# A change to a kernel

A Trainium2 kernel in raw Bass. Each change is traced through the code before it is run; then its result is given, and at the end why.

## The inputs

The reference program's inputs, by name, type and shape:

~~~text
x: float32 [4, 512, 512]
ctx_2048: float32 [4, 64, 512]
mask_BxSxS2_ff0: float32 [4, 512, 64]
g_xattn: float32 [2]
g_ffn: float32 [2]
L0_xattn_wq: float32 [512, 2048]
L0_xattn_wk: float32 [512, 512]
L0_xattn_wv: float32 [512, 512]
L0_xattn_wo: float32 [2048, 512]
L0_xattn_wk_ctx: float32 [512, 512]
L0_xattn_wv_ctx: float32 [512, 512]
L0_xattn_q_norm_w: float32 [128]
L0_xattn_k_norm_w: float32 [128]
L0_ffn_gate_w: float32 [16, 512]
L0_ffn_w_gate: float32 [16, 512, 352]
L0_ffn_w_up: float32 [16, 512, 352]
L0_ffn_w_down: float32 [16, 352, 512]
L0_ffn_sw_gate: float32 [512, 704]
L0_ffn_sw_up: float32 [512, 704]
L0_ffn_sw_down: float32 [704, 512]
L1_xattn_wq: float32 [512, 512]
L1_xattn_bq: float32 [512]
L1_xattn_wk: float32 [512, 512]
L1_xattn_bk: float32 [512]
L1_xattn_wv: float32 [512, 512]
L1_xattn_bv: float32 [512]
L1_xattn_wo: float32 [512, 512]
L1_xattn_bo: float32 [512]
L1_ffn_w1: float32 [2048, 512]
L1_ffn_g1: float32 [512]
L1_ffn_w2: float32 [2048, 512]
L1_ffn_g2: float32 [512]
L1_ffn_w3: float32 [512, 2048]
L1_ffn_g3: float32 [2048]
~~~

## The kernel

This version passes the check below. Parts that the changes do not touch are left out, as marked.

~~~python
from contextlib import ExitStack
import numpy as np
import concourse.bass as bass
from concourse import mybir
F32 = mybir.dt.float32
F32R = mybir.dt.float32r
BF16 = mybir.dt.bfloat16
F16 = mybir.dt.float16
I32 = mybir.dt.int32
ALU = mybir.AluOpType
ACT = mybir.ActivationFunctionType
AX = mybir.AxisListType
P = 128
B = 4
L = 512
D = 512
KD = D // P
NT = B * L // P
BT = L // P
T = 64
HD = 128
KVH = 4
GH = 4
KEYS = T + L
E = 16
TOPK = 4
I = 352
IS = 704
CAP = 256
EXPERT_TILES = -(-I // P)
H1 = 16
D1 = D // H1
F1 = 2048
# ... lines 34 to 36 left out
BIG = 1536.0
ROUND = 12582912.0 + 0x6600
def low_half(ap):
    return ap.bitcast(F16).rearrange("p (n two) -> p n two", two=2)[:, :, 0]
class Chain:
    def __init__(self, eng, sem):
        self.eng, self.sem, self.before, self.count = eng, sem, 0, 0
    def base(self, before):
        self.before, self.count = before, 0
    def link(self, ins):
        self.count += 1
        ins.then_inc(self.sem, 1)
    def order(self):
        self.eng.wait_ge(self.sem, self.before + self.count)
class Scope:
    def __init__(self, nc, ctx, stage):
        self.nc, self.ctx, self.stage, self.sems = nc, ctx, stage, []
        ctx.callback(self.clear)
    def clear(self):
        self.nc.clear_and_free_semaphores(self.sems)
        self.nc.all_engine_barrier()
    def sb(self, name, shape, dt=F32):
        return self.ctx.enter_context(self.nc.sbuf_tensor(f"{self.stage}_{name}", shape, dt))
    def ps(self, name, shape, dt=F32):
        return self.ctx.enter_context(self.nc.psum_tensor(f"{self.stage}_{name}", shape, dt))
    def sem(self, name):
        self.sems.append(self.nc.alloc_semaphore(f"{self.stage}_{name}"))
        return self.sems[-1]
# ... lines 65 to 70 left out
def attention0_stage(nc, x, ident, tri, gates, xT, x_in, ctx_in, wq_in, wk_in, wv_in, wo_in, wkc_in, wvc_in, qw_in, kw_in, g_xattn, g_ffn,
# ... lines 72 to 95 left out
    NH = GH + 1
# ... lines 97 to 159 left out
    def keys(t):
        return T + P * (t % BT + 1)
    def par(t):
        return t // BT % 2
    with ExitStack() as ctx:
        s_ = Scope(nc, ctx, "a0")
        raw = s_.sb("raw", [P, KD, 512])
        whi = s_.sb("whi", [P, 2, KD, 512], F32R)
        wlo = s_.sb("wlo", [P, 2, KD, 512], F32R)
# ... lines 169 to 171 left out
        sw = {n: s_.sb(f"sin_{n}", [P, BT, 2, HD // 2]) for n in "qk"}
# ... lines 173 to 185 left out
        sq = s_.sb("sq", [P, NH, HD])
# ... lines 187 to 192 left out
        ssc, msc, src = (s_.sb(n, [P, 2, KVH]) for n in ("ssc", "msc", "src"))
# ... lines 194 to 201 left out
        ctx_raw = qa[:].rearrange("p u h d -> p (u h d)")[:, 0:2 * D].rearrange("p (t d) -> p t d", t=2)
        wkv = pw[:].rearrange("p u n -> p (u n)").rearrange("p (k a n) -> p k a n", k=KD, a=2)
        even, odd = (pr[u][:].rearrange("p h n -> p (h n)") for u in range(2))
        ctxT = [home.rearrange("p (k n) -> p k n", k=KD) for home in (even[:, 0:D], tern[:].rearrange("p u n -> p (u n)").bitcast(F32))]
# ... lines 206 to 212 left out
        S = s_.ps("S", [P, 4, 512])
        TR = s_.ps("TR", [P, 2, 512])
        A = s_.ps("A", [P, 2, 512])
        ctx_loaded, tab_loaded, raw_loaded = s_.sem("ctx_loaded"), s_.sem("tab_loaded"), s_.sem("raw_loaded")
# ... lines 217 to 221 left out
        x_loaded = [s_.sem(f"x_loaded{b}") for b in range(B)]
# ... lines 223 to 241 left out
        SPLIT = KEYS // 2
# ... lines 243 to 628 left out
                        sem, count = {"P": (pT_ready, turn(before[2])), "T": (qT_ready, tile), "K": (kT_ready, tile),
                                      "Z": (ctx_copied, tile), "R": (xT_ready, tile), "H": (ck_copied, tile)}[before[0]]
# ... lines 631 to 745 left out
def ffn0_front_stage(nc, x, ident, tri, gates, gate_in, consts, sg_in, su_in, sd_in, ex_raw, ex_loaded, ex_weights,
                     xn_dram, y_dram, ids, slot_weight, xg, gathered):
    IT = [P] * 5 + [IS - 5 * P]
    AT = [sum(IT[:j]) for j in range(len(IT))]
    NI = len(IT)
    R0 = IT[0]
    NE = NT * E
    RING = 4
    NS = CAP // P
# ... lines 755 to 757 left out
    with ExitStack() as ctx:
        s = Scope(nc, ctx, "m")
        gh, gl, uh, ul = (ctx.enter_context(nc.sbuf_tensor(f"m_{q}", [P, KD, IS], F32R, side="right"))
                          for q in ("gh", "gl", "uh", "ul"))
        dh, dl = (s.sb(q, [R0, NI, D], F32R) for q in ("dh", "dl"))
        with ExitStack() as early:
            landing = early.enter_context(nc.sbuf_tensor("m_landing", [P, 2, NI * L], F32))
        midh, midl = (s.sb(q, [P, NI, L], F32R) for q in ("midh", "midl"))
        raw = [landing[:, z, 0:KD * IS].rearrange("p (k n) -> p k n", k=KD) for z in range(2)]
# ... lines 767 to 769 left out
        sil, mid = (s.sb(q, [P, 2, L]) for q in ("sil", "mid"))
# ... lines 771 to 780 left out
        lg, pm, mask, rank, valid, part, pos, eq, tmp, wgt = (s.sb(q, [P, NT, E]) for q in (
            "lg", "pm", "mask", "rank", "valid", "part", "pos", "eq", "tmp", "wgt"))
        half = lg
# ... lines 784 to 789 left out
        ones = s.sb("ones", [P, NE])
        red, inv = s.sb("red", [P, NT]), s.sb("inv", [P, NT])
# ... lines 792 to 800 left out
        DN = s.ps("DN", [P, 2, 512])
        LG = s.ps("LG", [P, 512])
        R = s.ps("R", [P, 512])
        w_loaded = [[s.sem(f"w_loaded{j}{k}") for k in range(KD)] for j in range(2)]
# ... lines 805 to 810 left out
        turned, copied, gw_turned, gw_ready, lg_ready = (s.sem(q) for q in ("turned", "copied", "gw_turned", "gw_ready", "lg_ready"))
        x_hi, x_lo, gu_full, silu_done, mid_done, mid_hi, mid_lo, dn_full, x_done = (s.sem(q) for q in (
            "x_hi", "x_lo", "gu_full", "silu_done", "mid_done", "mid_hi", "mid_lo", "dn_full", "x_done"))
# ... lines 814 to 854 left out
            def _(pool):
                pool.wait_ge(half_ready, 1)
                for i in range(NT):
                    pool.wait_ge(var_ready, i + 1)
                    pool.tensor_tensor(rstd[:, i % 2], veps[:, i % 2], mhalf[:], ALU.pow).then_inc(rstd_ready, 1)
                for r in range(RING):
                    pool.wait_ge(stored[r], 16 * NT // RING)
                pool.wait_ge(ids_ready, 1)
                for e in range(2):
                    for t in range(NS):
                        pool.indirect_dma_start(out=xg[:, e, t], out_offset=None, in_=xn_dram,
                                                in_offset=bass.IndirectOffsetOnAxis(ap=ids[:, NS * e + t:NS * e + t + 1], axis=0)).then_inc(gathered[e], 16)
# ... lines 867 to 1000 left out
                def step(ins):
                    c.link(ins)
                    c.order()
# ... lines 1004 to 1190 left out
    return (side[:, 0:gu].rearrange("p (k n) -> p k n", k=KD), side[:, gu:2 * gu].rearrange("p (k n) -> p k n", k=KD),
            side[:, 2 * gu:2 * gu + EXPERT_TILES * D].rearrange("p (k n) -> p k n", k=EXPERT_TILES))
def load_expert(sp, raw, loaded, e, wg_in, wu_in, wd_in):
    g, up, d = expert_parts(raw)
    for dst, src in ((g, wg_in), (up, wu_in)):
        sp.dma_start(dst, src[bass.ds(e, 1)].rearrange("o (k p) n -> p (o k) n", p=P)).then_inc(loaded, 16)
    wd = wd_in[bass.ds(e, 1)].rearrange("o i n -> (o i) n")
# ... lines 1198 to 1204 stand in the diff
    GU = KD * I
    FULL = 2 * GU + (NI - 1) * D
    TAIL = IT[-1][1]
# ... lines 1208 to 1225 stand in the diff
        dn_full, dn_copied = s.sem("dn_full"), s.sem("dn_copied")
        def pieces(j):
            if j < 2:
                return [(slice(0, P), slice(j * GU, (j + 1) * GU))]
            return [(slice(0, P), slice(2 * GU, FULL)), (slice(0, TAIL), slice(FULL, FULL + D))]
        with nc.Block() as block:
            @block.sync
            def _(sp):
                for e in range(2, E):
                    sp.wait_ge(gu_lo, 2 * (e - 1))
# ... lines 1236 to 1241 stand in the diff
                    return bass.IndirectOffsetOnAxis(ap=ids[:, NS * e + t:NS * e + t + 1], axis=0)
                def gather(e):
                    pool.wait_ge(x_turned, e - 1)
                    for t in range(NS):
                        pool.indirect_dma_start(out=xg[:, e % 2, t], out_offset=None, in_=xn_dram,
                                                in_offset=slots(e, t)).then_inc(gathered[e % 2], 16)
# ... lines 1248 to 1253 left out
                def add(e):
                    if e > 0:
                        pool.wait_ge(added, 16 * NS * e)
                    for t in range(NS):
                        pool.wait_ge(dn_copied, NS * e + t + 1)
                        pool.indirect_dma_start(out=y_dram, out_offset=slots(e, t), in_=eo[:, e % 2, t], in_offset=None,
                                                compute_op=ALU.add).then_inc(added, 16)
                split_lo(0)
                for e in range(E):
                    if e + 2 < E:
                        gather(e + 2)
                    if e + 1 < E:
# ... lines 1266 to 1271 stand in the diff
                def turn(e):
                    pe.wait_ge(gathered[e % 2], 16 * NS * (e // 2 + 1))
                    if e >= 1:
                        pe.wait_ge(x_lo, e)
                    for t in range(NS):
# ... lines 1277 to 1282 stand in the diff
                    gh, uh, dh = expert_parts(whi[u])
                    gl, ul, dl = expert_parts(wlo[u])
                    pe.wait_ge(x_lo, e + 1)
                    for t, (i0, rows) in enumerate(IT):
                        n = NI * e + t
                        if n >= 2:
                            pe.wait_ge(mid_done, n - 1)
                        for side, (wh, wl) in enumerate(((gh, gl), (uh, ul))):
                            if t == 0:
                                pe.wait_ge(gu_lo, 2 * e + side + 1)
                            for k in range(KD):
# ... lines 1294 to 1299 stand in the diff
                    for t in range(NS):
                        if e >= 1:
                            pe.wait_ge(dn_copied, NS * (e - 1) + t + 1)
                        for k, (i0, rows) in enumerate(IT):
                            if t == 0:
                                pe.wait_ge(mid_lo, NI * e + k + 1)
                            tok = slice(t * P, (t + 1) * P)
# ... lines 1307 to 1314 stand in the diff
                        if e >= 2:
                            act.wait_ge(dn_full, NS * (e - 1))
                    for q, cs in pieces(j):
                        last = act.activation(whi[e % 2][q, cs], raw[q, e % 2, cs], ACT.Copy)
                    last.then_inc(whi_ready, 1)
                def split_x(e):
# ... lines 1321 to 1333 left out
                for e in range(E):
                    for t, (i0, rows) in enumerate(IT):
                        n = NI * e + t
                        act.wait_ge(gu_full, n + 1)
                        if n >= 2:
                            act.wait_ge(mid_done, n - 1)
                        act.activation(sil[0:rows, n % 2], GUP[0:rows, n % 2, 0], ACT.Silu).then_inc(silu_done, 1)
                        act.wait_ge(mid_done, n + 1)
                        if t == 0 and e >= 2:
                            act.wait_ge(dn_full, NS * (e - 1))
# ... lines 1344 to 1352 stand in the diff
                    ve.wait_ge(x_hi, e + 1)
                    for t in range(NS):
                        tok = slice(t * P, (t + 1) * P)
                        last = ve.tensor_tensor(xgl[:, e % 2, :, tok], TR[:, t].rearrange("p (k t) -> p k t", k=KD),
                                                xgh[:, e % 2, :, tok].bitcast(F32), ALU.subtract)
                    last.then_inc(x_lo, 1)
                def split_down(e):
                    ve.wait_ge(whi_ready, NW * e + NW)
# ... lines 1361 to 1368 stand in the diff
                        ve.wait_ge(silu_done, n + 1)
                        ve.tensor_tensor(mid[0:rows, n % 2], GUP[0:rows, n % 2, 1], sil[0:rows, n % 2], ALU.mult).then_inc(mid_done, 1)
# ... lines 1371 to 1538 stand in the diff
    DVE_ORDER = "b0 D0 o0 M0 x0 Y0 N0 m0"
    POOL_ORDER = "B0 s0 p0 A0"
    AHEAD = {"PE": {"T": 2, "Q": 1, "K": 1, "S": 0, "P": -1, "V": -1, "U": -2, "Y": -2},
             "ACT": {"c": 3, "v": 3, "q": 2, "i": 1, "k": 1, "e": 0, "t": -1, "O": -1},
             "DVE": {"b": 3, "m": 3, "x": 2, "D": 0, "M": 0, "N": -1, "o": -2, "Y": -2},
             "POOL": {"B": 2, "p": 3, "s": 0, "A": -2}}
# ... lines 1545 to 1552 left out
    with ExitStack() as ctx:
        s_ = Scope(nc, ctx, "a1")
        ident_h = s_.sb("ident_h", [P, P], F16)
        half, mhalf, big = s_.sb("half", [P, 1]), s_.sb("mhalf", [P, 1]), s_.sb("big", [P, 1])
# ... lines 1557 to 1568 left out
        inv = s_.sb("inv", [P, H1 // 2, 2])
# ... lines 1570 to 1582 left out
        const_ready, dve = s_.sem("const_ready"), s_.sem("dve")
# ... lines 1584 to 1589 left out
        biased, x_done, turned = s_.sem("biased"), s_.sem("x_done"), s_.sem("turned")
        with nc.Block() as block:
            @block.sync
            def _(sp):
                prefetch(sp, turned)
            @block.gpsimd
            def _(pool):
                pool.wait_ge(const_ready, 6)
                def do(name, n, s):
                    u = s % 2
                    if name == "B":
                        pool.wait_ge(cx_ready, s + 1)
                        pool.tensor_tensor(x[:, s], x[:, s], gbo[:], ALU.add).then_inc(biased, 1)
                    if name == "p":
                        pool.wait_ge(var_ready, s + 1)
                        if s > 1:
                            pool.wait_ge(m_ready, 2 * (s - 1))
                        pool.tensor_tensor(root[:, u], var[:, u], half[:], ALU.pow).then_inc(root_ready, 1)
                        pool.tensor_tensor(unroot[:, u], var[:, u], mhalf[:], ALU.pow).then_inc(root_ready, 1)
                    if name == "s":
                        pool.wait_ge(max_ready, s + 1)
                        pool.tensor_tensor(p[:, u], p[:, u], pm[:, u].unsqueeze(2).broadcast_to([P, H1, T]), ALU.subtract).then_inc(centred, 1)
                    if name == "A":
                        pool.wait_ge(y_ready, s + 1)
                        pool.wait_ge(biased, s + 1)
                        pool.tensor_tensor(x[:, s], x[:, s], y[:, u], ALU.add).then_inc(x_done, 1)
                walk("POOL", POOL_ORDER, do)
# ... lines 1617 to 1665 left out
                def link(ins):
                    c.link(ins)
                    c.order()
# ... lines 1669 to 1825 left out
        ident_h = s_.sb("ident_h", [P, P], F16)
        big = s_.sb("big", [P, 1])
        half, mhalf, vbias, sbias = s_.sb("half", [P, 1]), s_.sb("mhalf", [P, 1]), s_.sb("vbias", [P, 1]), s_.sb("sbias", [P, 1])
# ... lines 1829 to 1850 left out
        const_ready, dve = s_.sem("const_ready"), s_.sem("dve")
# ... lines 1852 to 1872 left out
            def _(sp):
                out_rows = out.rearrange("b t d -> (b t) d")
                for s in range(NT):
                    sp.wait_ge(x_done, s + 1)
                    sp.dma_start(out_rows[s * P:(s + 1) * P, :], x[:, s]).then_inc(stored, 16)
                sp.wait_ge(stored, 16 * NT)
            @block.gpsimd
            def _(pool):
                pool.wait_ge(const_ready, 10)
                def do(name, n, s):
                    u = s % 2
                    if name == "h":
                        pool.wait_ge(h_ready, NC * s + n + 1)
                        if s > 1:
                            pool.wait_ge(hq_ready, 2 * (s - 2) + n // 2 + 1)
                        pool.tensor_tensor(hg[:, u, part(n)], h[:, u, part(n)], g3[:, part(n)], ALU.mult).then_inc(hg_ready, 1)
                    if name == "y":
                        pool.wait_ge(cx_ready, s + 1)
                        if s > 1:
                            pool.wait_ge(xq_ready, 2 * (s - 2) + n + 1)
                        pool.tensor_tensor(y[:, u, n], cx[:, u], g12[:, n], ALU.mult).then_inc(y_ready, 1)
                    if name == "t":
                        pool.wait_ge(ss_ready, s + 1)
                        pool.tensor_tensor(rooth[:, u], ssum[:, u], half[:], ALU.pow).then_inc(rooth_ready, 1)
                        pool.tensor_tensor(unrooth[:, u], ssum[:, u], mhalf[:], ALU.pow).then_inc(rooth_ready, 1)
                    if name == "p":
                        pool.wait_ge(var_ready, s + 1)
                        pool.tensor_tensor(root[:, u], var4[:, u], half[:], ALU.pow).then_inc(root_ready, 1)
                        pool.tensor_tensor(unroot[:, u], var4[:, u], mhalf[:], ALU.pow).then_inc(root_ready, 1)
                walk(POOL_ORDER, do)
# ... lines 1903 to 1949 left out
                def link(ins):
                    c.link(ins)
                    c.order()
# ... lines 1953 to 1980 left out
                        ve.tensor_scalar(xqT[:, u].rearrange("p k t -> p (k t)"), TB[:, TB_USE["T", s, 0] % 2], BIG, None,
                                         ALU.subtract).then_inc(xq_copied, 1)
# ... lines 1983 to 2048 left out
def build(nc, a, consts, out):
    with ExitStack() as ctx:
        def sb(scope, name, shape, dt=F32):
            return scope.enter_context(nc.sbuf_tensor(name, shape, dt))
        x = sb(ctx, "x_res", [P, NT, D])
        ident = sb(ctx, "ident_f32", [P, P])
        tri = sb(ctx, "tri_f32", [P, P])
        gates = sb(ctx, "gates", [P, 4])
        mean, at = sb(ctx, "mean", [P, 3]), sb(ctx, "at", [P, 3])
        tern_dram = [nc.dram_tensor(f"tern{j}", shape, BF16).ap() for j, shape in enumerate(((F1, D), (F1, D), (D, F1)))]
# ... lines 2059 to 2067 left out
        xn_dram = nc.dram_tensor("xn_rows", (NT * P + CAP, D), F32).ap()
        y_dram = nc.dram_tensor("y_rows", (NT * P + CAP, D), F32).ap()
        bridge, kept = ctx.enter_context(ExitStack()), ctx.enter_context(ExitStack())
        added = ctx.enter_context(nc.semaphore("expert_added"))
        att_loaded = [ctx.enter_context(nc.semaphore(f"att_loaded{j}")) for j in range(6)]
        x_loaded = [ctx.enter_context(nc.semaphore(f"x_loaded{b}")) for b in range(B)]
        with ExitStack() as layer:
            RAW, OUT = [P, 2, 2 * KD * I + EXPERT_TILES * D], [P, 2, CAP // P, D]
            with nc.sbuf_tensor("expert_out", OUT, F32, side="right") as eo, nc.sbuf_tensor("expert_raw", RAW, F32, side="right") as raw:
                pass
            ids = sb(kept, "ids", [P, E * CAP // P], I32)
            slot_weight = sb(kept, "slot_weight", [P, E * CAP // P])
            xg = sb(kept, "xg", [P, 2, CAP // P, D])
            shared = Scope(nc, layer, "ex")
            loaded = [shared.sem(f"loaded{u}") for u in range(2)]
            gathered = [shared.sem(f"gathered{u}") for u in range(2)]
            weights = (a["L0_ffn_w_gate"], a["L0_ffn_w_up"], a["L0_ffn_w_down"])
            ffn0_front_stage(nc, x, ident, tri, gates, a["L0_ffn_gate_w"], consts, a["L0_ffn_sw_gate"], a["L0_ffn_sw_up"],
                             a["L0_ffn_sw_down"], raw, loaded, weights, xn_dram, y_dram, ids, slot_weight, xg, gathered)
            ctx_raw, bv, gbo = sb(kept, "ctx_raw", [P, 2, D]), sb(kept, "bv", [P, D]), sb(kept, "gbo", [P, D])
            bq, bk = sb(kept, "bq", [P, KD]), sb(kept, "bk", [P, KD])
            def load_attention1(sp):
                sp.dma_start(ctx_raw[:], a["ctx_2048"].rearrange("b t d -> (b t) d").rearrange("(t p) d -> p t d", p=P)).then_inc(att_loaded[4], 16)
                for j, w in enumerate(("wk", "wv", "wq", "wo")):
                    sp.dma_start(x[:, j * KD:(j + 1) * KD], a[f"L1_xattn_{w}"].rearrange("(o p) c -> p o c", p=P)).then_inc(att_loaded[j], 16)
                with nc.allow_non_contiguous_dma(reason="one bias column per partition"):
                    sp.dma_start(bk[:], a["L1_xattn_bk"].rearrange("(o p) -> p o", p=P)).then_inc(att_loaded[5], 16)
# ... lines 2095 to 2126 stand in the diff
    inv = (1.0 / np.float32(10000.0) ** (np.arange(0, HD, 2, dtype=np.float32) / np.float32(HD))).astype(np.float32)
    ang = np.outer(np.arange(L, dtype=np.float32), inv).astype(np.float32)
    ang = np.concatenate([ang, ang], -1)
    sign = np.where(np.arange(HD) < HD // 2, -1.0, 1.0).astype(np.float32)
    q = np.arange(P)
    NS = CAP // P
    parts = np.zeros((P, NT, 5))
# ... lines 2134 to 2165 left out
~~~

## The check

Each version is built for the chip and then run in the instruction-level simulator with its race detector on. The run must end, and the outputs must be finite and agree with the reference within bounds. A version can fail by a data race, a semaphore race, a deadlock, NaN or inf, wrong values, a read of memory that it has not written, or a refusal by the build. The simulator fills memory that was never written with NaN and refuses most reads of bytes that still belong to an earlier tile.

## Change 1, to the kernel above

~~~diff
--- before.py
+++ after.py
@@ -1198,7 +1198,8 @@
     full = (EXPERT_TILES - 1) * P
     sp.dma_start(d[:, 0:EXPERT_TILES - 1], wd[0:full].rearrange("(k p) n -> p k n", p=P)).then_inc(loaded, 16)
     sp.dma_start(d[0:I - full, EXPERT_TILES - 1], wd[full:I]).then_inc(loaded, 16)
-def experts_stage(nc, ident, xn_dram, y_dram, wg_in, wu_in, wd_in, raw, loaded, ids, slot_weight, xg, gathered, eo, added, load_next):
+def experts_stage(nc, ident, xn_dram, y_dram, wg_in, wu_in, wd_in, raw, loaded, ids, slot_weight, xg, gathered, eo, added, load_next,
+                  homes, attention, x, mean, at, gates, mask_in, att_loaded, x_loaded):
     IT = [(0, 128), (128, 128), (256, 96)]
     NI = len(IT)
     NS = CAP // P
@@ -1208,18 +1209,31 @@
     NW = 3
     with ExitStack() as ctx:
         s = Scope(nc, ctx, "e")
-        whi = [s.sb(f"whi{u}", [P, 2 * GU + NI * D], F32R) for u in range(2)]
-        wlo = [s.sb(f"wlo{u}", [P, 2 * GU + NI * D], F32R) for u in range(2)]
-        xgh = s.sb("xgh", [P, 2, KD, CAP], F32R)
-        xgl = s.sb("xgl", [P, 2, KD, CAP], F32R)
-        sil = s.sb("sil", [P, 2, CAP])
-        midh = s.sb("midh", [P, 2, NI, CAP], F32R)
-        midl = s.sb("midl", [P, 2, NI, CAP], F32R)
-        TR = s.ps("TR", [P, NS, 512])
-        GUP = s.ps("GUP", [P, 2, 2, CAP])
-        DN = s.ps("DN", [P, NS, 512])
-        MID = s.ps("MID", [P, 2, 512])
+        whi, wlo, xgh, xgl, sil, midh, midl = homes["sbuf"]
+        TR, GUP, MID, DN = homes["psum"]
         mid = MID[:, :, 0:CAP]
+        wT, sq, gsw, mask, kbd, vbd, ctx_raw, bk, bv, bq, gbo, amax, sw, inv, ident_h, scalars = attention
+        att_turns = s.ps("att_turns", [P, 2, 512])
+        M = s.ps("M", [P, 2, 512])
+        TRB = s.ps("TRB", [P, 2, 1024], F16)
+        w_raw = x[:].rearrange("p (j o) d -> p j o d", j=4)
+        kvT = raw[:, 0, 0:2 * KD * D].rearrange("p (w k n) -> p w k n", w=2, k=KD)
+        ones, nbig = raw[:, 0, 2 * KD * D:2 * KD * D + P], raw[:, 0, 2 * KD * D + P:2 * KD * D + P + 1]
+        wi = raw[:, 1, 0:2 * KD * D].rearrange("p (w o n) -> p w o n", w=2, o=KD)
+        ctxT = xg[:, 0].rearrange("p t d -> p (t d)").rearrange("p (k n) -> p k n", k=KD)
+        vs = xg[:, 1]
+        diag = ctx_raw[:, 0].rearrange("p (o n) -> p o n", o=KD)
+        one_m, ratio, lu, um, lnu = (scalars[:, j] for j in range(5))
+        SCALE = float(np.float32(1.0 / np.sqrt(D1)))
+        TURNS = [(ctx_raw[:, t], ctxT[:, :, t * P:(t + 1) * P]) for t in range(2)]
+        TURNS += [(w_raw[:, w, o], kvT[:, w, :, o * P:(o + 1) * P]) for w in range(2) for o in range(KD)]
+        ACT_TURNS, DVE_TURNS = (0, 1, 2, 3, 6, 8), (4, 5, 7, 9)
+        *w_loaded, ctx_loaded, bias_loaded = att_loaded
+        const_ready, ones_ready, quant_ready, diag_ready = s.sem("const_ready"), s.sem("ones_ready"), s.sem("quant_ready"), s.sem("diag_ready")
+        tr_full, tr_act, tr_dve, trb_full, trb_act, trb_dve = (s.sem(q) for q in (
+            "tr_full", "tr_act", "tr_dve", "trb_full", "trb_act", "trb_dve"))
+        m_full, m_act, m_dve, mask_loaded, lu_ready, ln_ready, dve = (s.sem(q) for q in (
+            "m_full", "m_act", "m_dve", "mask_loaded", "lu_ready", "ln_ready", "dve"))
         whi_ready, gu_lo, down_lo = s.sem("whi_ready"), s.sem("gu_lo"), s.sem("down_lo")
         x_turned, x_hi, x_lo = s.sem("x_turned"), s.sem("x_hi"), s.sem("x_lo")
         gu_full, silu_done, mid_done, mid_hi, mid_lo = (s.sem(q) for q in ("gu_full", "silu_done", "mid_done", "mid_hi", "mid_lo"))
@@ -1236,6 +1250,15 @@
                     sp.wait_ge(down_lo, e - 1)
                     load_expert(sp, raw[:, e % 2], loaded[e % 2], e, wg_in, wu_in, wd_in)
                 load_next(sp)
+                sp.wait_ge(dn_full, NS * E)
+                sp.dma_start(mask[:], mask_in.rearrange("b t k -> (b t) k").rearrange("(s p) k -> p s k", p=P)).then_inc(mask_loaded, 16)
+                sp.wait_ge(tr_full, len(TURNS))
+                sp.wait_ge(quant_ready, 2 * KD)
+                sp.wait_ge(added, 16 * NS * E)
+                for b in range(B):
+                    sp.dma_start(x[:, b * BT:(b + 1) * BT, :],
+                                 y_dram[b * L:(b + 1) * L].rearrange("(t p) d -> p t d", p=P)).then_inc(x_loaded[b], 16)
+                sp.wait_ge(mask_loaded, 16)
             @block.gpsimd
             def _(pool):
                 def slots(e, t):
@@ -1266,6 +1289,12 @@
                         split_lo(e + 1)
                     if e >= 1:
                         add(e - 1)
+                pool.wait_ge(dn_full, NS * (E - 1))
+                pool.memset(kbd[:].rearrange("p g b n -> p (g b n)"), 0.0).then_inc(const_ready, 1)
+                pool.memset(vbd[:].rearrange("p b j n -> p (b j n)"), 0.0).then_inc(const_ready, 1)
+                pool.wait_ge(const_ready, 2)
+                for side in range(2):
+                    pool.memset(vbd[side * T:(side + 1) * T, :, :, 2 * D1 + side], 1.0).then_inc(const_ready, 1)
                 add(E - 1)
             @block.tensor
             def _(pe):
@@ -1277,6 +1306,47 @@
                         for k in range(KD):
                             last = pe.transpose(TR[:, t, k * P:(k + 1) * P], xg[:, e % 2, t, k * P:(k + 1) * P], ident[:])
                     last.then_inc(x_turned, 1)
+                def wait_copy(n):
+                    if n in ACT_TURNS:
+                        pe.wait_ge(tr_act, ACT_TURNS.index(n) + 1)
+                    else:
+                        pe.wait_ge(tr_dve, DVE_TURNS.index(n) + 1)
+                def att_turn(n):
+                    if n == 0:
+                        pe.wait_ge(ctx_loaded, 16)
+                    if n in (2, 2 + KD):
+                        pe.wait_ge(w_loaded[n // (2 + KD)], 16)
+                    if n >= 2:
+                        wait_copy(n - 2)
+                    for k in range(KD):
+                        last = pe.transpose(att_turns[:, n % 2, k * P:(k + 1) * P], TURNS[n][0][:, k * P:(k + 1) * P], ident[:])
+                    last.then_inc(tr_full, 1)
+                def keys(o):
+                    if o == 0:
+                        for n in (3, 5):
+                            wait_copy(n)
+                        pe.wait_ge(mid_done, NI * E)
+                    if o >= 2:
+                        pe.wait_ge((m_dve, m_act)[o % 2], 1)
+                    for k in range(KD):
+                        last = pe.matmul(M[:, o % 2, 0:B * T], kvT[:, 0, k, o * P:(o + 1) * P], ctxT[:, k], start=k == 0, stop=k == KD - 1)
+                    last.then_inc(m_full, 1)
+                def values(t):
+                    if t == 0:
+                        for n in (8, 9):
+                            wait_copy(n)
+                    pe.wait_ge((m_dve, m_act)[t], 2)
+                    for k in range(KD):
+                        last = pe.matmul(M[:, t], ctxT[:, k, t * P:(t + 1) * P], kvT[:, 1, k], start=k == 0, stop=k == KD - 1)
+                    last.then_inc(m_full, 1)
+                def quant_turn(n):
+                    w, o = n // KD, n % KD
+                    pe.wait_ge(quant_ready, n + 1)
+                    if n >= 2:
+                        pe.wait_ge((trb_act, trb_dve)[n % 2], n // 2)
+                    for k in range(KD):
+                        last = pe.transpose(TRB[:, n % 2, k * P:(k + 1) * P], low_half(wi[:, w, o, k * P:(k + 1) * P]), ident_h[:])
+                    last.then_inc(trb_full, 1)
                 turn(0)
                 for e in range(E):
                     u = e % 2
@@ -1294,6 +1364,9 @@
                                 last = mm3(pe, GUP[0:rows, n % 2, side], wh[:, k, i0:i0 + rows], wl[:, k, i0:i0 + rows],
                                            xgh[:, u, k], xgl[:, u, k], k == 0, k == KD - 1)
                         last.then_inc(gu_full, 1)
+                        if e == E - 1:
+                            att_turn(2 * t)
+                            att_turn(2 * t + 1)
                     if e + 1 < E:
                         turn(e + 1)
                     pe.wait_ge(down_lo, e + 1)
@@ -1307,8 +1380,45 @@
                             last = mm3(pe, DN[:, t], midh[0:rows, u, k, tok], midl[0:rows, u, k, tok], dh[0:rows, k], dl[0:rows, k],
                                        k == 0, k == NI - 1)
                         last.then_inc(dn_full, 1)
+                att_turn(6)
+                att_turn(7)
+                keys(0)
+                keys(1)
+                att_turn(8)
+                att_turn(9)
+                keys(2)
+                keys(3)
+                for n in range(KD):
+                    quant_turn(n)
+                values(0)
+                values(1)
+                pe.wait_ge(diag_ready, 1)
+                pe.wait_ge(ones_ready, 1)
+                pe.wait_ge(m_dve, 3)
+                for o in range(KD):
+                    last = pe.matmul(M[:, 0, o * P:(o + 1) * P], ones, diag[:, o], start=True, stop=True)
+                last.then_inc(m_full, 1)
+                for n in range(KD, 2 * KD):
+                    quant_turn(n)
             @block.scalar
             def _(act):
+                def copy_turn(n):
+                    act.wait_ge(tr_full, n + 1)
+                    act.activation(TURNS[n][1], att_turns[:, n % 2].rearrange("p (k t) -> p k t", k=KD), ACT.Copy).then_inc(tr_act, 1)
+                def keys(o):
+                    act.wait_ge(m_full, o + 1)
+                    if o == 1:
+                        act.wait_ge(const_ready, 4)
+                        act.wait_ge(bias_loaded, 64)
+                    for h in range(4):
+                        q = slice(D1 * h, D1 * (h + 1))
+                        last = act.activation(kbd[q, o, :, h * T:(h + 1) * T], M[q, 1, 0:B * T].rearrange("p (b t) -> p b t", b=B),
+                                              ACT.Identity, bias=bk[q, o:o + 1])
+                    last.then_inc(m_act, 1)
+                def copy_weight(n):
+                    act.wait_ge(trb_full, n + 1)
+                    act.activation(wT[n // KD][:, :, n % KD * P:(n % KD + 1) * P], TRB[:, n % 2, 0:D].rearrange("p (k t) -> p k t", k=KD),
+                                   ACT.Identity, bias=nbig).then_inc(trb_act, 1)
                 def split_hi(e, j):
                     if j == 0:
                         act.wait_ge(loaded[e % 2], 64 * (e // 2 + 1))
@@ -1344,9 +1454,21 @@
                         act.activation(midh[0:rows, e % 2, t], mid[0:rows, n % 2], ACT.Copy).then_inc(mid_hi, 1)
                         if e + 1 < E:
                             split_hi(e + 1, t)
+                        elif t < 2:
+                            copy_turn(2 * t)
+                            copy_turn(2 * t + 1)
                     if e + 1 < E:
                         split_x(e + 1)
                     scale(e)
+                copy_turn(6)
+                keys(1)
+                copy_turn(8)
+                keys(3)
+                act.wait_ge(ones_ready, 2)
+                for n in range(0, 2 * KD, 2):
+                    copy_weight(n)
+                act.wait_ge(lu_ready, 1)
+                act.activation(lnu, lu, ACT.Ln).then_inc(ln_ready, 1)
             @block.vector
             def _(ve):
                 def split_x(e):
@@ -1361,8 +1483,44 @@
                     for q, cs in pieces(2):
                         last = ve.tensor_tensor(wlo[e % 2][q, cs], raw[q, e % 2, cs], whi[e % 2][q, cs].bitcast(F32), ALU.subtract)
                     last.then_inc(down_lo, 1)
+                c = Chain(ve, dve)
+                def step(ins):
+                    c.link(ins)
+                    c.order()
+                def copy_turn(n):
+                    ve.wait_ge(tr_full, n + 1)
+                    ve.tensor_copy(TURNS[n][1], att_turns[:, n % 2].rearrange("p (k t) -> p k t", k=KD)).then_inc(tr_dve, 1)
+                def sizes(w):
+                    ve.wait_ge(w_loaded[2 + w], 16)
+                    for o in range(KD):
+                        c.link(ve.tensor_reduce(amax[:, w, o:o + 1], w_raw[:, 2 + w, o], AX.X, ALU.max, apply_absolute_value=True))
+                def quantise(w):
+                    for o in range(KD):
+                        ve.tensor_scalar(wi[:, w, o], w_raw[:, 2 + w, o], inv[:, w, o:o + 1], ROUND, ALU.mult, ALU.add).then_inc(quant_ready, 1)
+                def keys(o):
+                    ve.wait_ge(m_full, o + 1)
+                    if o == 0:
+                        ve.wait_ge(const_ready, 4)
+                    for h in range(4):
+                        q = slice(D1 * h, D1 * (h + 1))
+                        last = ve.tensor_scalar(kbd[q, o, :, h * T:(h + 1) * T], M[q, 0, 0:B * T].rearrange("p (b t) -> p b t", b=B),
+                                                bk[q, o:o + 1], None, ALU.add)
+                    last.then_inc(m_dve, 1)
+                def values(t):
+                    ve.wait_ge(m_full, KD + t + 1)
+                    ve.tensor_tensor(vs[:, t], M[:, t], bv[:], ALU.add).then_inc(m_dve, 1)
+                    ve.wait_ge(m_dve, 3 + t)
+                    for half in range(2):
+                        src = vs[half * T:(half + 1) * T, t].rearrange("p (j s d) -> p j s d", s=2, d=D1)
+                        for side in range(2):
+                            c.link(ve.tensor_copy(vbd[side * T:(side + 1) * T, 2 * t + half, :, side * D1:(side + 1) * D1], src[:, :, side]))
+                def copy_weight(n):
+                    ve.wait_ge(trb_full, n + 1)
+                    ve.tensor_scalar(wT[n // KD][:, :, n % KD * P:(n % KD + 1) * P], TRB[:, n % 2, 0:D].rearrange("p (k t) -> p k t", k=KD),
+                                     BIG, None, ALU.subtract).then_inc(trb_dve, 1)
                 split_x(0)
                 split_down(0)
+                c.link(ve.tensor_copy(ident_h[:], ident[:]))
                 for e in range(E):
                     for t, (i0, rows) in enumerate(IT):
                         n = NI * e + t
@@ -1371,168 +1529,51 @@
                         ve.wait_ge(mid_hi, n + 1)
                         ve.tensor_tensor(midl[0:rows, e % 2, t], mid[0:rows, n % 2], midh[0:rows, e % 2, t].bitcast(F32),
                                          ALU.subtract).then_inc(mid_lo, 1)
+                        if (e, t) == (E - 1, 0):
+                            sizes(0)
                     if e + 1 < E:
                         split_x(e + 1)
                         split_down(e + 1)
-def attention1_setup_stage(nc, ident, gates, ctx_raw, raw, bk, bv, bq, gbo, mask_in, wT, sq, gsw, mask, kbd, vbd, x, y_dram, added,
-                           att_loaded, x_loaded, mean, at):
-    SCALE = float(np.float32(1.0 / np.sqrt(D1)))
-    with ExitStack() as ctx:
-        s = Scope(nc, ctx, "b")
-        ctxT = s.sb("ctxT", [P, KD, B * T])
-        kvT = s.sb("kvT", [P, 2, KD, D])
-        amax = s.sb("amax", [P, 2, KD])
-        sw = s.sb("sw", [P, 2, KD])
-        inv = s.sb("inv", [P, 2, KD])
-        wi = raw[:, 2:4]
-        diag = s.sb("diag", [P, KD, P])
-        ones = s.sb("ones", [P, P])
-        nbig = s.sb("nbig", [P, 1])
-        ident_h = s.sb("ident_h", [P, P], F16)
-        vs = s.sb("vs", [P, 2, D])
-        TR = s.ps("TR", [P, 2, 512])
-        TRB = s.ps("TRB", [P, 2, 1024], F16)
-        M = s.ps("M", [P, 2, 512])
-        one_m, ratio, u, um, lnu = (s.sb(n, [P, 3]) for n in ("one_m", "ratio", "u", "um", "lnu"))
-        u_ready, ln_ready = s.sem("u_ready"), s.sem("ln_ready")
-        *loaded, ctx_loaded, bias_loaded = att_loaded
-        dve, const_ready, quant_ready, diag_ready = s.sem("dve"), s.sem("const_ready"), s.sem("quant_ready"), s.sem("diag_ready")
-        tr_full, tr_copied, trb_full, trb_copied = s.sem("tr_full"), s.sem("tr_copied"), s.sem("trb_full"), s.sem("trb_copied")
-        m_full, m_read = s.sem("m_full"), s.sem("m_read")
-        mask_loaded = s.sem("mask_loaded")
-        TURNS = [(ctx_raw[:, t], ctxT[:, :, t * P:(t + 1) * P]) for t in range(2)]
-        TURNS += [(raw[:, w, o], kvT[:, w, :, o * P:(o + 1) * P]) for w in range(2) for o in range(KD)]
-        with nc.Block() as block:
-            @block.sync
-            def _(sp):
-                sp.dma_start(mask[:], mask_in.rearrange("b t k -> (b t) k").rearrange("(s p) k -> p s k", p=P)).then_inc(mask_loaded, 16)
-                sp.wait_ge(added, 16 * E * CAP // P)
-                for b in range(B):
-                    if b == 0:
-                        sp.wait_ge(tr_full, len(TURNS))
-                    if b == 2:
-                        sp.wait_ge(trb_full, 2 * KD)
-                    sp.dma_start(x[:, b * BT:(b + 1) * BT, :],
-                                 y_dram[b * L:(b + 1) * L].rearrange("(t p) d -> p t d", p=P)).then_inc(x_loaded[b], 16)
-                sp.wait_ge(mask_loaded, 16)
-            @block.tensor
-            def _(pe):
-                pe.wait_ge(ctx_loaded, 16)
-                for r, (src, _) in enumerate(TURNS):
-                    if r in (2, 2 + KD):
-                        pe.wait_ge(loaded[r // (2 + KD)], 16)
-                    if r >= 2:
-                        pe.wait_ge(tr_copied, r - 1)
-                    for k in range(KD):
-                        last = pe.transpose(TR[:, r % 2, k * P:(k + 1) * P], src[:, k * P:(k + 1) * P], ident[:])
-                    last.then_inc(tr_full, 1)
-                pe.wait_ge(tr_copied, len(TURNS))
-                use = 0
-                for o in range(KD):
-                    if use >= 2:
-                        pe.wait_ge(m_read, use - 1)
-                    for k in range(KD):
-                        last = pe.matmul(M[:, use % 2, 0:B * T], kvT[:, 0, k, o * P:(o + 1) * P], ctxT[:, k], start=k == 0, stop=k == KD - 1)
-                    last.then_inc(m_full, 1)
-                    use += 1
-                for t in range(2):
-                    pe.wait_ge(m_read, use - 1)
-                    for k in range(KD):
-                        last = pe.matmul(M[:, use % 2], ctxT[:, k, t * P:(t + 1) * P], kvT[:, 1, k], start=k == 0, stop=k == KD - 1)
-                    last.then_inc(m_full, 1)
-                    use += 1
-                pe.wait_ge(diag_ready, 1)
-                pe.wait_ge(m_read, use - 1)
-                for o in range(KD):
-                    last = pe.matmul(M[:, use % 2, o * P:(o + 1) * P], ones[:], diag[:, o], start=True, stop=True)
-                last.then_inc(m_full, 1)
-                for w in range(2):
-                    for o in range(KD):
-                        r = w * KD + o
-                        pe.wait_ge(quant_ready, r + 1)
-                        if r >= 2:
-                            pe.wait_ge(trb_copied, r - 1)
-                        for k in range(KD):
-                            last = pe.transpose(TRB[:, r % 2, k * P:(k + 1) * P], low_half(wi[:, w, o, k * P:(k + 1) * P]), ident_h[:])
-                        last.then_inc(trb_full, 1)
-            @block.scalar
-            def _(act):
-                for r, (_, dst) in enumerate(TURNS):
-                    act.wait_ge(tr_full, r + 1)
-                    act.activation(dst, TR[:, r % 2].rearrange("p (k t) -> p k t", k=KD), ACT.Copy).then_inc(tr_copied, 1)
-                for r in range(2 * KD):
-                    w, o = r // KD, r % KD
-                    act.wait_ge(trb_full, r + 1)
-                    act.activation(wT[w][:, :, o * P:(o + 1) * P], TRB[:, r % 2, 0:D].rearrange("p (k t) -> p k t", k=KD),
-                                   ACT.Identity, bias=nbig[:]).then_inc(trb_copied, 1)
-                act.wait_ge(u_ready, 1)
-                act.activation(lnu[:], u[:], ACT.Ln).then_inc(ln_ready, 1)
-            @block.gpsimd
-            def _(pool):
-                pool.memset(kbd[:].rearrange("p g b n -> p (g b n)"), 0.0).then_inc(const_ready, 1)
-                pool.memset(vbd[:].rearrange("p b j n -> p (b j n)"), 0.0).then_inc(const_ready, 1)
-                pool.wait_ge(const_ready, 2)
-                for side in range(2):
-                    r = slice(side * T, (side + 1) * T)
-                    pool.memset(vbd[r, :, :, 2 * D1 + side], 1.0).then_inc(const_ready, 1)
-            @block.vector
-            def _(ve):
-                c = Chain(ve, dve)
-                def step(ins):
-                    c.link(ins)
-                    c.order()
-                c.link(ve.memset(ones[:], 1.0))
-                c.link(ve.memset(nbig[:], -BIG))
-                c.link(ve.tensor_copy(ident_h[:], ident[:]))
-                for w in range(2):
-                    ve.wait_ge(loaded[2 + w], 16)
-                    for o in range(KD):
-                        c.link(ve.tensor_reduce(amax[:, w, o:o + 1], raw[:, 2 + w, o], AX.X, ALU.max, apply_absolute_value=True))
+                copy_turn(4)
+                copy_turn(5)
+                sizes(1)
                 c.order()
                 step(ve.tensor_scalar(sw[:], amax[:], 1.0 / 127.0, 1e-8, ALU.mult, ALU.max))
                 step(ve.reciprocal(inv[:], sw[:]))
+                copy_turn(7)
+                ve.wait_ge(gu_lo, 2 * E)
+                quantise(0)
+                keys(0)
+                copy_turn(9)
+                quantise(1)
+                keys(2)
+                copy_weight(1)
+                copy_weight(3)
+                ve.memset(ones, 1.0).then_inc(ones_ready, 1)
+                ve.memset(nbig, -BIG).then_inc(ones_ready, 1)
                 for o in range(KD):
                     last = ve.tensor_scalar(diag[:, o], ident[:], sw[:, 1, o:o + 1], None, ALU.mult)
                 last.then_inc(diag_ready, 1)
-                ve.wait_ge(const_ready, 4)
                 ve.wait_ge(bias_loaded, 64)
                 c.link(ve.tensor_scalar(sq[:], sw[:, 0], SCALE, None, ALU.mult))
                 c.link(ve.tensor_scalar(bq[:], bq[:], SCALE, None, ALU.mult))
                 c.link(ve.tensor_scalar(gbo[:], gbo[:], gates[:, 2:3], None, ALU.mult))
-                use = 0
-                for o in range(KD):
-                    ve.wait_ge(m_full, use + 1)
-                    for h in range(4):
-                        r = slice(D1 * h, D1 * (h + 1))
-                        last = ve.tensor_scalar(kbd[r, o, :, h * T:(h + 1) * T], M[r, use % 2, 0:B * T].rearrange("p (b t) -> p b t", b=B),
-                                                bk[r, o:o + 1], None, ALU.add)
-                    last.then_inc(m_read, 1)
-                    use += 1
-                for t in range(2):
-                    ve.wait_ge(m_full, use + 1)
-                    ve.tensor_tensor(vs[:, t], M[:, use % 2], bv[:], ALU.add).then_inc(m_read, 1)
-                    use += 1
-                    ve.wait_ge(m_read, use)
-                    for half in range(2):
-                        src = vs[half * T:(half + 1) * T, t].rearrange("p (j s d) -> p j s d", s=2, d=D1)
-                        for side in range(2):
-                            c.link(ve.tensor_copy(vbd[side * T:(side + 1) * T, 2 * t + half, :, side * D1:(side + 1) * D1], src[:, :, side]))
-                ve.wait_ge(m_full, use + 1)
-                ve.tensor_scalar(gsw[:], M[:, use % 2], gates[:, 2:3], None, ALU.mult).then_inc(m_read, 1)
-                for w in range(2):
-                    for o in range(KD):
-                        ve.tensor_scalar(wi[:, w, o], raw[:, 2 + w, o], inv[:, w, o:o + 1], ROUND, ALU.mult, ALU.add).then_inc(quant_ready, 1)
-                        ve.wait_ge(quant_ready, w * KD + o + 1)
-                step(ve.tensor_scalar(one_m[:], mean[:], -1.0, 1.0, ALU.mult, ALU.add))
-                step(ve.reciprocal(ratio[:], one_m[:]))
-                step(ve.scalar_tensor_tensor(ratio[:], ratio[:], 2.0, mean[:], ALU.mult, ALU.mult))
-                ve.tensor_scalar(u[:], ratio[:], 1.0, 1.0 + 2.0 ** -23, ALU.add, ALU.max).then_inc(u_ready, 1)
-                ve.wait_ge(u_ready, 1)
-                step(ve.tensor_scalar(um[:], u[:], 1.0, None, ALU.subtract))
-                step(ve.reciprocal(um[:], um[:]))
-                step(ve.scalar_tensor_tensor(um[:], ratio[:], 0.5 / 127.0, um[:], ALU.mult, ALU.mult))
+                step(ve.tensor_scalar(one_m, mean[:], -1.0, 1.0, ALU.mult, ALU.add))
+                step(ve.reciprocal(ratio, one_m))
+                step(ve.scalar_tensor_tensor(ratio, ratio, 2.0, mean[:], ALU.mult, ALU.mult))
+                ve.tensor_scalar(lu, ratio, 1.0, 1.0 + 2.0 ** -23, ALU.add, ALU.max).then_inc(lu_ready, 1)
+                ve.wait_ge(lu_ready, 1)
+                step(ve.tensor_scalar(um, lu, 1.0, None, ALU.subtract))
+                step(ve.reciprocal(um, um))
+                step(ve.scalar_tensor_tensor(um, ratio, 0.5 / 127.0, um, ALU.mult, ALU.mult))
+                values(0)
+                values(1)
+                ve.wait_ge(m_full, KD + 3)
+                c.link(ve.tensor_scalar(gsw[:], M[:, 0], gates[:, 2:3], None, ALU.mult))
+                copy_weight(5)
+                copy_weight(7)
                 ve.wait_ge(ln_ready, 1)
-                step(ve.tensor_tensor(at[:], lnu[:], um[:], ALU.mult))
+                step(ve.tensor_tensor(at[:], lnu, um, ALU.mult))
 def attention1_stage(nc, x, x_loaded, ident, wT, sq, bq, gsw, gbo, mask, kbd, vbd, prefetch):
     PE_ORDER = "S0 U0 P0 Q0 P1 T0 Y0 V0 K0 V1"
     ACT_ORDER = "q0 t0 i0 t1 c0 v0 k0 e0 O0"
@@ -2095,32 +2136,42 @@
                     sp.dma_start(bq[:], a["L1_xattn_bq"].rearrange("(o p) -> p o", p=P)).then_inc(att_loaded[5], 16)
                 sp.dma_start(bv[:], a["L1_xattn_bv"].partition_broadcast(P)).then_inc(att_loaded[5], 16)
                 sp.dma_start(gbo[:], a["L1_xattn_bo"].partition_broadcast(P)).then_inc(att_loaded[5], 16)
+            amax, sw, inv = (sb(kept, q, [P, 2, KD]) for q in ("w_amax", "w_scale", "w_inv"))
+            ident_h, scalars = sb(kept, "w_ident_h", [P, P], F16), sb(kept, "w_scalars", [P, 5, 3])
             bridge.enter_context(nc.sbuf_tensor("expert_out_kept", OUT, F32, side="right"))
-            layer.enter_context(nc.sbuf_tensor("expert_raw_kept", RAW, F32, side="right"))
-            experts_stage(nc, ident, xn_dram, y_dram, *weights, raw, loaded, ids, slot_weight, xg, gathered, eo, added, load_attention1)
+            bridge.enter_context(nc.sbuf_tensor("expert_raw_kept", RAW, F32, side="right"))
+            with ExitStack() as experts:
+                HALVES, TURNED, MIDDLE = [P, 2 * KD * I + EXPERT_TILES * D], [P, 2, KD, CAP], [P, 2, EXPERT_TILES, CAP]
+                pairs = [[sb(experts, f"e_w{half}{u}", HALVES, F32R) for half in ("hi", "lo")] for u in range(2)]
+                xgh, xgl = (sb(experts, f"e_xg{half}", TURNED, F32R) for half in "hl")
+                sil = sb(experts, "e_sil", [P, 2, CAP])
+                midh, midl = (sb(experts, f"e_mid{half}", MIDDLE, F32R) for half in "hl")
+                psum = [experts.enter_context(nc.psum_tensor(f"e_{q}", shape, F32)) for q, shape in (
+                    ("TR", [P, CAP // P, 512]), ("GUP", [P, 2, 2, CAP]), ("MID", [P, 2, 512]), ("DN", [P, CAP // P, 512]))]
+                homes = {"sbuf": ([p[0] for p in pairs], [p[1] for p in pairs], xgh, xgl, sil, midh, midl), "psum": psum}
+            att = kept.enter_context(ExitStack())
+            wT = [sb(att, f"wT{w}", [P, KD, D], BF16) for w in range(2)]
+            kbd = sb(att, "kbd", [P, KD, B, 4 * T])
+            vbd = sb(att, "vbd", [P, B, H1 // 2, 2 * D1 + 2])
+            sq, gsw = sb(att, "sq", [P, KD]), sb(att, "gsw", [P, D])
+            mask = sb(att, "mask", [P, NT, T])
+            attention = (wT, sq, gsw, mask, kbd, vbd, ctx_raw, bk, bv, bq, gbo, amax, sw, inv, ident_h, scalars)
+            experts_stage(nc, ident, xn_dram, y_dram, *weights, raw, loaded, ids, slot_weight, xg, gathered, eo, added, load_attention1,
+                          homes, attention, x, mean, at, gates, a["mask_BxSxS2_ff0"], att_loaded, x_loaded)
         with ExitStack() as weights:
-            with ExitStack() as att:
-                wT = [sb(att, f"wT{w}", [P, KD, D], BF16) for w in range(2)]
-                sq, gsw = sb(att, "sq", [P, KD]), sb(att, "gsw", [P, D])
-                mask = sb(att, "mask", [P, NT, T])
-                kbd = sb(att, "kbd", [P, KD, B, 4 * T])
-                vbd = sb(att, "vbd", [P, B, H1 // 2, 2 * D1 + 2])
-                raw = x[:].rearrange("p (j o) d -> p j o d", j=4)
-                attention1_setup_stage(nc, ident, gates, ctx_raw, raw, bk, bv, bq, gbo, a["mask_BxSxS2_ff0"], wT, sq, gsw, mask, kbd, vbd,
-                                       x, y_dram, added, att_loaded, x_loaded, mean, at)
-                bridge.close()
-                w12T = [weights.enter_context(nc.sbuf_tensor(f"w12T{j}", [P, KD, F1], BF16, side="right")) for j in range(2)]
-                w3T = weights.enter_context(nc.sbuf_tensor("w3T", [P, F1 // P, D], BF16, side="right"))
-                g12 = weights.enter_context(nc.sbuf_tensor("g12", [P, 2, D], F32, side="right"))
-                g3 = weights.enter_context(nc.sbuf_tensor("g3", [P, F1], F32, side="right"))
-                def turn_weights(sp, turned):
-                    for w, d in zip((*w12T, w3T), tern_dram):
-                        sp.dma_start_transpose(w[:], d).then_inc(turned, 16)
-                    sp.dma_start(g12[:, 0], a["L1_ffn_g1"].partition_broadcast(P)).then_inc(turned, 16)
-                    sp.dma_start(g12[:, 1], a["L1_ffn_g2"].partition_broadcast(P)).then_inc(turned, 16)
-                    sp.dma_start(g3[:], a["L1_ffn_g3"].partition_broadcast(P)).then_inc(turned, 16)
-                    sp.wait_ge(turned, 96)
-                attention1_stage(nc, x, x_loaded, ident, wT, sq, bq, gsw, gbo, mask, kbd, vbd, turn_weights)
+            bridge.close()
+            w12T = [weights.enter_context(nc.sbuf_tensor(f"w12T{j}", [P, KD, F1], BF16, side="right")) for j in range(2)]
+            w3T = weights.enter_context(nc.sbuf_tensor("w3T", [P, F1 // P, D], BF16, side="right"))
+            g12 = weights.enter_context(nc.sbuf_tensor("g12", [P, 2, D], F32, side="right"))
+            g3 = weights.enter_context(nc.sbuf_tensor("g3", [P, F1], F32, side="right"))
+            def turn_weights(sp, turned):
+                for w, d in zip((*w12T, w3T), tern_dram):
+                    sp.dma_start_transpose(w[:], d).then_inc(turned, 16)
+                sp.dma_start(g12[:, 0], a["L1_ffn_g1"].partition_broadcast(P)).then_inc(turned, 16)
+                sp.dma_start(g12[:, 1], a["L1_ffn_g2"].partition_broadcast(P)).then_inc(turned, 16)
+                sp.dma_start(g3[:], a["L1_ffn_g3"].partition_broadcast(P)).then_inc(turned, 16)
+                sp.wait_ge(turned, 96)
+            attention1_stage(nc, x, x_loaded, ident, wT, sq, bq, gsw, gbo, mask, kbd, vbd, turn_weights)
             kept.close()
             ffn1_stage(nc, x, ident, gates, g12, g3, w12T, w3T, at, out)
 def host_constants():
~~~

### Trace

1. The diff in order.
- Signature: adds `homes`, `attention`, `x` and the loading semaphores.
- Stage head: SBUF and PSUM tensors come from `homes`. New `att_turns`, `M`, `TRB`. Views `kvT`, `ones`, `nbig` in `raw[:, 0]`, `wi` in `raw[:, 1]`, `ctxT` and `vs` in `xg`, `diag` in `ctx_raw`. New semaphores.
- SP: mask load, then x reload.
- Pool: `kbd`/`vbd` memsets before `add(E - 1)`.
- PE: ten `att_turn`, keys, values, eight `quant_turn`, four ones matmuls.
- ACT: turn copies, `keys(1)`, `keys(3)`, even `copy_weight`, `Ln`.
- DVE: the rest of the setup, odd `copy_weight`. The old setup stage goes.
- `build`: small kept tensors, homes opened and closed, `att` allocated over them, `raw` held by `bridge`.

2. PSUM. Homes: TR banks 0-1, GUP 2-3 (2·2·256·4 = 4096 B), MID 4-5, DN 6-7. The new tensors reuse 0-5.
- `att_turns` over TR: `att_turn(0)` follows the e=15 GU group, which passed `pe.wait_ge(x_lo, e + 1)`, and x_lo follows x_hi. TR's readers are done.
- M over GUP: `keys(0)` waits `mid_done` 48, after both GUP readers.
- TRB over MID: the e=15 down matmuls waited `mid_lo` 48, the last MID reader. Eight banks suffice.

3. SBUF overlay. Each home weight tensor is (2·1408 + 1536)·4 = 17408 B, in order hi0, lo0, hi1, lo1.
- `wT` takes 0-8192, `kbd` to 24576, `vbd` to 33024, then `sq`, `gsw`, with `mask` ending near 39200. So mask lies in hi1, and everything before gsw's tail lies in hi0/lo0.
- Can Pool's memset hit live weights? `pool.wait_ge(dn_full, NS * (E - 1))` is 30, meaning expert 14, the last user of u=0, is finished. Nothing splits into u=0 afterwards.
- The mask DMA waits `dn_full` 32, covering hi1.
- gsw is written after `m_full` 7, behind every expert matmul.

4. Raw views. `kvT` is 4096 floats, `ones` 4096-4224, `nbig` 4224, inside 4352.
- The first kvT write, `copy_turn(2)`, needs `tr_full` 3. PE gets there after waiting `gu_lo` 32 and, in e=14, `down_lo` 15, so raw slot 0 has no reader left.
- `wi` is written after `ve.wait_ge(gu_lo, 2 * E)`. ACT's read of slot 1 ended before `split_down(15)`, which waits `whi_ready` 48.
- `ctxT` replaces xg slot 0, last read by `turn(14)`, earlier on PE.

5. Turn ring on PE.
- Turns 2 and 3 wait `tr_act` 1 and 2. Turns 4 and 5 wait `tr_act` 3 and 4. ACT copies 0-3 in e=15, t=0 and 1.
- Turns 6 and 7 wait `tr_dve` 1 and 2, from DVE's copies 4 and 5 after its expert loop.
- Turns 8 and 9 wait `tr_act` 5 and `tr_dve` 3. DVE reaches `copy_turn(7)` before `keys(0)`, so no cycle.
- `keys(2)` waits `m_dve` 1 and `keys(3)` waits `m_act` 1; both readers run without further PE work. This part advances.

6. Biases. The removed DVE code waited `const_ready` 4 and `bias_loaded` 64 before reading `bk`. Now ACT's `keys(1)` has both, while DVE's `keys(0)` has only `const_ready`.
- Is there an indirect path? `m_full` 1 comes from PE `keys(0)`, which waits on turn copies and mid_done. Pool's chain has no bias wait. `w_loaded[3]` is an earlier DMA's semaphore, and the Trainium skill's page on DMA says DMAs through one queue are not ordered in completion.
- So DVE's read of `bk` is unordered with its load. In time the small load was issued long before, so its data is very likely present. This is a race candidate.

7. The quantised turns, by hand. PE after `keys(3)` runs `quant_turn` 0 to 3.
- n=0: `quant_ready` 1, bank 0, `trb_full` 1. n=1: bank 1, `trb_full` 2.
- n=2: `pe.wait_ge((trb_act, trb_dve)[n % 2], n // 2)` is `trb_act` ≥ 1.
- Who raises it? Only ACT's `copy_weight(0)`. ACT reaches that after `keys(3)` and `act.wait_ge(ones_ready, 2)`.
- Who raises `ones_ready`? Only DVE's `ve.memset(ones, 1.0)` and `ve.memset(nbig, -BIG)`. They stand after `copy_weight(1)` and `copy_weight(3)`.
- `copy_weight(1)` waits `trb_full` 2, which is met. `copy_weight(3)` executes `ve.wait_ge(trb_full, 4)`, which needs `quant_turn(2)` and `quant_turn(3)`.
- PE is stopped in `quant_turn(2)` with `trb_full` at 2.

8. Can any other increment break this? `trb_act` appears only in ACT's `copy_weight`, `ones_ready` only in the two memsets, and `trb_full` only in `quant_turn`. All three semaphores are new in this stage, so lines left out from before cannot raise them. The cycle holds: PE waits for ACT (`trb_act` 1), ACT for DVE (`ones_ready` 2), DVE for PE (`trb_full` 4). Each engine's waits stop its stream, so it holds on every schedule.

9. Remaining places.
- SP: `quant_ready` 8 is reached, since `quantise(1)` precedes the stop. `added` 512 comes from Pool, independent of the cycle. The x reload would follow all w_raw reads, through `tr_full` 10 and `quant_ready` 8.
- `ident_h` is ordered by `c.order()` before `quantise`.
- `diag` overwrites `ctx_raw[:, 0]`, read by turn 0, long done.
- Kept tensors grow by about 0.4 KiB. `memset` starts at partitions 0 and 64, and Pool touches no PSUM.

10. Weighing. The overlays in PSUM, weights, raw and xg close on printed waits. Two faults remain: the missing bias wait in DVE's `keys(0)`, which may be reported as a race, and the three-engine cycle around `ones_ready`. The cycle is certain on every schedule, and a static look at the semaphores would find it as well. The race lies earlier in the stream but touches data that has most likely landed. The forecast is a deadlock, with PE in `quant_turn(2)`, ACT before `copy_weight(0)` and DVE in `copy_weight(3)`.

Verdict before the run: it deadlocks (chance of passing: 2 in 100).

### Result

The version failed with a data race.

~~~text
RaceCondition: Single-core race (core 0)
READ(bk) without proper synchronization with prior op WRITE(bk) that updates att_loaded5 to 16, but this READ only waited on att_loaded5 >= 0 since its last clear or decrement (16 increments before that are not counted). The prior op is SDMA packets on HWDGE queue of SP (qSPDynamicHW) engines 0,1,2,3,4,5,6,7,8,9,10,11,12,13,14,15 (#336 on engine 0).
Prior Instruction I-14676 :  SP DMACopy out=[dt.float32@bk_set:[[4, 128], [1, 4], [1, 1]]] in=[dt.float32@in_L1_xattn_bk_dram_set:[[1, 128], [128, 4], [1, 1]]] queue=qSPDynamicHW mode=Copy oob_is_err=True cce_op=AluOpType.bypass single_packet=False ant_dge_precooked=True  update:S[att_loaded5]+=16
Current Instruction I-17771 : DVE TensorScalarPtr wait:S[e_const_ready]>=4 out=[dt.float32@kbd_set:[[4096, 32], [256, 4], [1, 64]]] in=[dt.float32@e_M_set:[[1024, 32], [1, 256]], dt.float32@bk_set:[[4, 32], [1, 1]]] op0=AluOpType.add reverse0=False op1=AluOpType.bypass reverse1=False apply_transpose=False is_tensor_scalar_addr=False is_scalar_tensor_tensor=False is_tensor_tensor_scan=False negate_second_output=False 
~~~

## Trying a fix

Step 6: I-17771 is DVE's `keys(0)`, reading `bk` after `e_const_ready` >= 4, unordered with I-14676's load, whose `att_loaded5` is `bias_loaded`. It needs `bias_loaded` 64. Steps 7 and 8's cycle remains; both memsets must precede `copy_weight(3)` to raise `ones_ready`.

~~~diff
--- before.py
+++ after.py
@@ -1502,4 +1502,5 @@
                     if o == 0:
                         ve.wait_ge(const_ready, 4)
+                        ve.wait_ge(bias_loaded, 64)
                     for h in range(4):
                         q = slice(D1 * h, D1 * (h + 1))
@@ -1548,8 +1549,8 @@
                 quantise(1)
                 keys(2)
+                ve.memset(ones, 1.0).then_inc(ones_ready, 1)
+                ve.memset(nbig, -BIG).then_inc(ones_ready, 1)
                 copy_weight(1)
                 copy_weight(3)
-                ve.memset(ones, 1.0).then_inc(ones_ready, 1)
-                ve.memset(nbig, -BIG).then_inc(ones_ready, 1)
                 for o in range(KD):
                     last = ve.tensor_scalar(diag[:, o], ident[:], sw[:, 1, o:o + 1], None, ALU.mult)
~~~

The four bias loads raise `bias_loaded` to 64 independently of DVE, so the wait orders `bk` without a new cycle. With `ones_ready` at 2 early, ACT copies turn 0, PE reaches `trb_full` 4 and DVE leaves `copy_weight(3)`. The memsets touch floats 4096 to 4224 of raw slot 0, beyond `kvT`, after expert 14's reads. A race hidden behind these two, in an overlay, is the remaining risk; a pass is more likely. Chance of passing: 84 in 100.

The patched version passed the check.

The run confirms that the two edits together leave no race or deadlock that the check reports; neither was tested alone, and the patched version was not run on a chip. The patch cures both faults and gives up no part of the change. The later `ve.wait_ge(bias_loaded, 64)` is now redundant. The forecast's "independently of DVE" is false: SP first passes `sp.wait_ge(down_lo, e - 1)`, and DVE raises `down_lo`, though to the needed 14 long before `keys(0)`.

## Why change 1 failed

A read of DMA-loaded bytes has to be ordered after the load, as by a wait for its full completion count, on the engine that reads or through a chain of waits. The rule comes from the message and from the Trainium skill's DMA page. Before the change, DVE's bias wait stood ahead of its keys loop. A chip may add a stale bias to `kbd`; with the load issued long before, that is possible, not certain.

The second rule follows from the semaphores: an engine may not stand in a wait whose count depends on an increment later in its own stream. Before the change, DVE's memsets headed its stream and ACT made every `TRB` copy, so no copy on DVE stood between them.

The trace in hindsight. Step 6 found the exact read and the missing wait. Step 10 misranked it: the race "touches data that has most likely landed". The checker asks for an ordering wait, so arrival time does not excuse the read. Step 10 also conceded that the race "lies earlier in the stream": DVE runs `keys(0)` before `copy_weight(3)`, and PE gives `m_full` 1 before `quant_turn(2)`. That "a static look at the semaphores would find it as well" was only supposed; the run reported the race.

The cycle of steps 7 and 8 stands by the printed code, though no run showed it alone. The patched version does not have it, since both memsets now precede DVE's `copy_weight(1)`.

To carry over. When a setup stage is merged and its work is split between engines, check on each engine that its first read of a DMA-loaded operand is ordered after the load, by its own wait or through a chain of waits, and that no increment stands behind a wait whose count depends, through the other engines, on that same increment. Rank an unordered read by its place in the stream, not by how early its load was issued.
